# A change to a kernel

A Trainium2 kernel in raw Bass. Each change is traced through the code before it is run; then its result is given, and at the end why.

## The inputs

From the reference program:

~~~python
kernel_name = 'mk_adj_preln_d1_adj_r2_8a8af9'
_drawn_inputs = setup_inputs
def setup_inputs(seed: int=0):
    np.random.seed(seed)
    _w = jnp.asarray
    def _rec_inputs():
        import jax
        import jax.numpy as jnp
        _gk = jax.random.key(seed)
        x = -0.000929 + 1 * jax.random.normal(jax.random.fold_in(_gk, 1), (4096, 128), jnp.float32)
        _w = (1.0 + jnp.arange(4096, dtype=jnp.float32)) ** (-0.5)
        _w = _w / _w.mean()
        _pij = jnp.clip(0.00390625 * _w[:, None] * _w[None, :], 0.0, 1.0)
        _a = jax.random.uniform(jax.random.fold_in(_gk, 2), (4096, 4096)) < _pij
        _af = _a.astype(jnp.float32)
        _af = _af * jax.random.uniform(jax.random.fold_in(_gk, 3), (4096, 4096), jnp.float32, 0.05, 1)
        adj = _af
        return (x, adj)
    x, adj = _rec_inputs()
    def _L0_gnn_setup():
        import jax, jax.numpy as jnp
        import numpy as np
        N = 4096
        F_IN = 128
        F_OUT = 128
        ALPHA = 0.2
        NEG_INF = -9000000000000000.0
        def _signed_adj(key, n, p=0.002):
            r = jax.random.uniform(key, (n, n), dtype=jnp.float32)
            return jnp.where(r < p, 1.0, jnp.where(r > 1.0 - p, -1.0, 0.0)).astype(jnp.float32)
        key = jax.random.key(seed)
        k_h, k_na, k_ea, k_w, k_a = jax.random.split(key, 5)
        h = jax.random.normal(k_h, (N, F_IN), dtype=jnp.float32)
        node_adj = _signed_adj(k_na, N)
        edge_adj = _signed_adj(k_ea, N)
        lim_w = 1.414 * np.sqrt(6.0 / (F_IN + F_OUT))
        W = jax.random.uniform(k_w, (F_IN, F_OUT), dtype=jnp.float32, minval=-lim_w, maxval=lim_w)
        lim_a = 1.414 * np.sqrt(6.0 / (2 * F_OUT + 1))
        a = jax.random.uniform(k_a, (2 * F_OUT, 1), dtype=jnp.float32, minval=-lim_a, maxval=lim_a)
        return {'h': h, 'node_adj': node_adj, 'edge_adj': edge_adj, 'W': W, 'a': a}
    _L0_gnn_all = _L0_gnn_setup()
    _L0_gnn_in = {k: v for k, v in _L0_gnn_all.items() if k in ('W', 'a')}
    del _L0_gnn_all
    return {'x': x, 'adj': adj, 'L0_gnn_W': _L0_gnn_in['W'], 'L0_gnn_a': _L0_gnn_in['a']}
def setup_inputs(seed=0):
    import zlib
    import numpy as np
    out = dict(_drawn_inputs(seed))
    spreads = {}
    factors = {}
    for name, (base, spread) in spreads.items():
        noise = np.random.default_rng([zlib.crc32(name.encode()), seed]).standard_normal(out[name].shape)
        drawn = base * np.exp(spread * noise) if base else spread * noise
        out[name] = jnp.asarray(drawn.astype(out[name].dtype))
    for name, factor in factors.items():
        out[name] = (out[name] * factor).astype(out[name].dtype)
    return out
~~~

## The kernel

This version passes the check below. Lines that stand in the diff are not repeated here, as marked.

~~~python
import numpy as np
import concourse.bass as bass
# ... lines 3 to 33 stand in the diff
        stats = sb("stats", [P, T, 6])
        mv = sb("mv", [P, T, 2])
        var_eps = sb("var_eps", [P, T])
        std = sb("std", [P, T])
# ... lines 38 to 106 stand in the diff
            nc.gpsimd.memset(ones[:, :], 1.0).then_inc(const_ready, 1)
# ... lines 108 to 113 stand in the diff
            for c in range(2):
                act.dma_start(a_sb[:, c:c + 1], a[c * F:(c + 1) * F, :]).then_inc(w_loaded, 16)
            act.wait_ge(wT_done, 1)
            nc.scalar.activation(W_T[:, :], ps[:, 0, 0:F], ACT.Copy).then_inc(wT_copied, 1)
            act.wait_ge(wa_done, 1)
            nc.scalar.activation(W_aug[:, F:F + 2], ps[:, 1, 0:2], ACT.Copy).then_inc(wa_copied, 1)
            act.wait_ge(var_ready, 1)
            nc.scalar.activation(std[:, :], var_eps[:, :], ACT.Sqrt).then_inc(std_ready, 1)
            for g in range(NG):
                act.wait_ge(hT_done, g + 1)
# ... lines 124 to 137 stand in the diff
            pe.wait_ge(w_loaded, 48)
            nc.tensor.transpose(ps[:, 0, 0:F], W_aug[:, 0:F], ident[:, :]).then_inc(wT_done, 1)
            pe.wait_ge(wT_copied, 1)
            nc.tensor.matmul(ps[:, 1, 0:2], W_T[:, :], a_sb[:, :], start=True, stop=True).then_inc(wa_done, 1)
            pe.wait_ge(wa_copied, 1)
            def project(g):
                pe.wait_ge(hT_copied, g + 1)
                if g >= 2:
                    pe.wait_ge(hw_copied, g - 1)
                for k in range(GRP):
                    b = 4 + 2 * (g % 2) + k // 2
                    o = 256 * (k % 2)
                    mm = nc.tensor.matmul(ps[:, b, o:o + F + 2], hT[:, g % 2, k * P:(k + 1) * P], W_aug[:, :],
                                          start=True, stop=True)
                mm.then_inc(hw_done, 1)
            for g in range(NG):
                pe.wait_ge(xn_ready, g + 1)
                if g >= 2:
                    pe.wait_ge(hT_copied, g - 1)
                for k in range(GRP):
                    tr = nc.tensor.transpose(ps[:, 2 + g % 2, k * P:(k + 1) * P], acc[:, g * GRP + k, :], ident[:, :])
                tr.then_inc(hT_done, 1)
# ... lines 160 to 193 stand in the diff
                    last = nc.vector.bn_stats(stats[:, t, :], x_sb[:, t, :])
            link(last)
            for t in range(T):
                last = nc.vector.bn_aggr(mv[:, t, :], stats[:, t, :])
            link(last)
            nc.vector.tensor_scalar(var_eps[:, :], mv[:, :, 1], EPS, None, ALU.add).then_inc(var_ready, 1)
            v.wait_ge(std_ready, 1)
            link(nc.vector.reciprocal(rstd0[:, :], std[:, :]))
            link(nc.vector.tensor_tensor(newton[:, :], rstd0[:, :], rstd0[:, :], ALU.mult))
            link(nc.vector.tensor_tensor(newton[:, :], newton[:, :], var_eps[:, :], ALU.mult))
            link(nc.vector.tensor_scalar(newton[:, :], newton[:, :], -0.5, 1.5, ALU.mult, ALU.add))
            link(nc.vector.tensor_tensor(rstd[:, :], rstd0[:, :], newton[:, :], ALU.mult))
            for g in range(NG):
                for t in range(g * GRP, (g + 1) * GRP):
                    last = nc.vector.tensor_scalar(acc[:, t, :], x_sb[:, t, :], mv[:, t, 0:1], rstd[:, t:t + 1],
                                                   ALU.subtract, ALU.mult)
                last.then_inc(xn_ready, 1)
            for g in range(NG):
                v.wait_ge(hw_done, g + 1)
                b = 4 + 2 * (g % 2)
                src = ps[:, b:b + 2, :].rearrange("p b (h c) -> p (b h) c", h=2)
# ... lines 215 to 269 stand in the diff
    from concourse.bass_utils import run_bass_kernel_spmd as run
    nc = bacc.Bacc("TRN2", target_bir_lowering=False, num_devices=1)
    arrays, args = {}, []
    for name in _INS:
        arr = np.ascontiguousarray(inputs[name])
        arrays[f"in_{name}"] = arr
        args.append(nc.dram_tensor(f"in_{name}", arr.shape, mybir.dt.from_np(arr.dtype), kind="ExternalInput").ap())
    out = nc.dram_tensor("out_0", inputs["x"].shape, mybir.dt.float32, kind="ExternalOutput").ap()
    build(nc, *args, out)
    res = run(nc, [arrays], core_ids=[0])
    return res.results[0]["out_0"]
~~~

## The check

Each version is built for the chip and then run in the instruction-level simulator with its race detector on. The run must end, and the outputs must be finite and agree with the reference within bounds. A version can fail by a data race, a semaphore race, a deadlock, NaN or inf, wrong values, a read of memory that it has not written, or a refusal by the build. The simulator fills memory that was never written with NaN and refuses most reads of bytes that still belong to an earlier tile. The race detector takes semaphore waits and drains, with what follows from them, as order. Queue order serves between TensorE's matmuls and transposes, except in the row-tile case below; on another engine it does not order a compute instruction's write after an earlier compute instruction's read, whatever the distance. It also counts as data races, when nothing orders them, two engines on one PSUM bank and 32-partition quadrant, reads included; two matmuls from different row tiles of one tiling mode into one bank and quadrant; and two Pool instructions in which different Q7 cores both read or both write the same 16 partitions, the cores being counted from each operand's start partition. A wait on an engine's compute instruction covers its earlier compute instructions. Most reads of SBUF or PSUM bytes last written under another tensor's name are refused, padding included.

## Change 1, to the kernel above

~~~diff
--- before.py
+++ after.py
@@ -3,31 +3,90 @@
 from concourse import mybir
 from contextlib import ExitStack
 P = 128
-def build(nc, x, adj, W, a, out):
-    fp32 = mybir.dt.float32
-    ALU = mybir.AluOpType
-    ACT = mybir.ActivationFunctionType
-    AX = mybir.AxisListType
-    N, F = x.shape
-    T = N // P
-    EPS = 1e-5
-    ALPHA = 0.2
-    BIG = 2.0 ** 53
-    GRP = 4
-    XG = 8
-    x_rows = x.rearrange("(t p) f -> p t f", p=P)
-    out_rows = out.rearrange("(t p) f -> p t f", p=P)
-    adj_rows = adj.rearrange("(t p) n -> p t n", p=P)
-    with ExitStack() as ctx:
-        def sb(name, shape, dt=fp32):
-            return ctx.enter_context(nc.sbuf_tensor(name, shape, dt))
-        def sem(name):
-            return ctx.enter_context(nc.semaphore(name))
+FP32 = mybir.dt.float32
+FP32R = mybir.dt.float32r
+BF16 = mybir.dt.bfloat16
+INT32 = mybir.dt.int32
+ALU = mybir.AluOpType
+ACT = mybir.ActivationFunctionType
+AX = mybir.AxisListType
+EPS = 1e-5
+ALPHA = 0.2
+Z_LOW, Z_HIGH = 1e-18, 1e30
+CB = 8
+F_COLS, U_COLS, ONE_COL, N_COLS = slice(0, 3), slice(3, 6), 6, 7
+class Group:
+    def __init__(self, phase, q0, pairs, low, blocks):
+        self.phase, self.q0, self.pairs, self.low = phase, q0, pairs, low
+        self.first = 0 if phase == 1 else low // CB
+        self.C = blocks // CB - self.first
+        self.positions = [(h, self.first + c) for h in range(2) for c in range(self.C)]
+    def product(self, c):
+        return self.phase == 2 or c < self.low // CB
+    def transposed_slot(self, pos):
+        return pos % 3
+    def evacuated_slot(self, pos):
+        return pos % {4: 4, 3: 3, 2: 4, 1: 2}[self.C]
+    def act_masks(self):
+        if self.phase == 1:
+            return [p for p, (h, c) in enumerate(self.positions) if self.product(c)]
+        return [p for p in range(2 * self.C) if p % 2 == 0]
+def schedule(T):
+    blocks = T
+    bounds = [(0, 5, 0), (5, 4, 8), (9, 4, 16), (13, 3, 24)]
+    groups = [Group(phase, q0, pairs, low, blocks) for phase in (1, 2) for q0, pairs, low in bounds]
+    n = tile = masks = pair = 0
+    loads = [0] * (2 * blocks // CB)
+    for g in groups:
+        g.n0, g.tile0, g.masks0, g.pair0, g.loads0 = n, tile, masks, pair, list(loads)
+        n += g.pairs * 2 * g.C
+        tile += 2 * g.pairs
+        masks += g.pairs * len(g.act_masks())
+        pair += g.pairs
+        for s in range(2 * g.C):
+            loads[s] += g.pairs
+    for name, slot_of, far in (("load_gap", lambda g, p: p, 8), ("transposed_gap", Group.transposed_slot, 3),
+                               ("evacuated_gap", Group.evacuated_slot, 4)):
+        last = {}
+        for g in groups:
+            gaps = [far] * (2 * g.C)
+            for i in range(g.pairs):
+                for p in range(2 * g.C):
+                    n = g.n0 + i * 2 * g.C + p
+                    s = slot_of(g, p)
+                    if s in last:
+                        gaps[p] = min(gaps[p], n - last[s])
+                    last[s] = n
+            g.__dict__[name] = gaps
+    return groups
+def shared_tensors(nc, ctx, T, F):
+    def sb(name, shape, dt=FP32):
+        return ctx.enter_context(nc.sbuf_tensor(name, shape, dt))
+    class S:
         x_sb = sb("x_sb", [P, T, F])
         hw = sb("hw", [P, T, F])
         uv = sb("uv", [P, T, 2])
         ident = sb("ident", [P, P])
         ones = sb("ones", [P, P])
+        flag = sb("flag", [P, 1], INT32)
+    return S
+def main_path(nc, S, x, adj, W, a, out):
+    N, F = x.shape
+    T = N // P
+    CW = CB * P
+    GRP = 4
+    NG = T // GRP
+    XG = 8
+    groups = schedule(T)
+    x_rows = x.rearrange("(t p) f -> p t f", p=P)
+    out_rows = out.rearrange("(t p) f -> p t f", p=P)
+    adj_rows = adj.rearrange("(t p) n -> p t n", p=P)
+    x_sb, hw, uv, ident, ones = S.x_sb, S.hw, S.uv, S.ident, S.ones
+    with ExitStack() as ctx:
+        def sb(name, shape, dt=FP32):
+            return ctx.enter_context(nc.sbuf_tensor(name, shape, dt))
+        def sem(name):
+            return ctx.enter_context(nc.semaphore(name))
         W_aug = sb("W_aug", [P, F + 2])
         W_T = sb("W_T", [P, F])
         a_sb = sb("a_sb", [P, 2])
@@ -38,69 +97,88 @@
         rstd0 = sb("rstd0", [P, T])
         newton = sb("newton", [P, T])
         rstd = sb("rstd", [P, T])
+        hT = sb("hT", [P, 2, GRP * P])
+        u_rest = sb("u_rest", [P, 2, T])
+        loaded_rows = sb("loaded_rows", [P, 2 * T // CB, CW])
+        high = sb("high", [P, 4, CW], FP32R)
+        low = sb("low", [P, 4, CW], FP32R)
+        mask = sb("mask", [P, 4, CW], BF16)
+        scratch = sb("scratch", [P, 2, CW], BF16)
+        G_high = sb("G_high", [P, T, F], FP32R)
+        G_low = sb("G_low", [P, T, F], FP32R)
+        cols = sb("cols", [P, T, N_COLS + 1], BF16)
+        G_pair = sb("G_pair", [P, 2, F])
+        f_pair = sb("f_pair", [P, 2])
+        f_rest = sb("f_rest", [P, 2, 2])
+        f_parts = sb("f_parts", [P, 2, 3], BF16)
         acc = sb("acc", [P, T, F])
-        hT = sb("hT", [P, 2, GRP * P])
-        bcast = sb("bcast", [P, 2, N])
-        row = sb("row", [P, N])
-        t1 = sb("t1", [P, N])
-        t2 = sb("t2", [P, N])
-        prob = sb("prob", [P, N])
-        probT = acc[:, :, :].rearrange("p t f -> p (t f)")
-        diag = sb("diag", [P, 2, P])
-        part = sb("part", [P, 4])
-        e_raw = sb("e_raw", [P, T, 2])
-        e_sc = sb("e_sc", [P, T, 2])
-        stat = sb("stat", [P, 4])
-        out_t = sb("out_t", [P, F])
-        ps = ctx.enter_context(nc.psum_tensor("ps", [P, 8, 512], fp32))
+        sums = sb("sums", [P, T, N_COLS + 1])
+        e_plus = sb("e_plus", [P, T])
+        Z = sb("Z", [P, T])
+        joined = sb("joined", [P, 2, F])
+        small = sb("small", [P, 8])
+        least = sb("least", [P, 2 * T // CB])
+        least_loaded = sb("least_loaded", [P, 2 * T // CB])
+        shift = sb("shift", [P, 2])
+        check = sb("check", [P, 4, T])
+        verdict = sb("verdict", [P, 4])
+        ps = ctx.enter_context(nc.psum_tensor("ps", [P, 8, 512], FP32))
         x_loaded = [sem(f"x_loaded{g}") for g in range(T // XG)]
         w_loaded = sem("w_loaded")
+        ident_zero = sem("ident_zero")
         const_ready = sem("const_ready")
-        ident_zero = sem("ident_zero")
         wT_done = sem("wT_done")
         wT_copied = sem("wT_copied")
         wa_done = sem("wa_done")
         wa_copied = sem("wa_copied")
-        bn_done = sem("bn_done")
         var_ready = sem("var_ready")
         std_ready = sem("std_ready")
-        dve = sem("dve")
         xn_ready = sem("xn_ready")
         hT_done = sem("hT_done")
         hT_copied = sem("hT_copied")
         hw_done = sem("hw_done")
         hw_copied = sem("hw_copied")
-        g_diag = sem("g_diag")
-        g_bc = sem("g_bc")
-        g_bcc = sem("g_bcc")
-        g_row = sem("g_row")
-        g_rowused = sem("g_rowused")
-        g_dve = sem("g_dve")
-        g_t = sem("g_t")
-        g_p = sem("g_p")
-        g_q = sem("g_q")
-        g_qT = sem("g_qT")
-        g_qTc = sem("g_qTc")
-        g_prod = sem("g_prod")
-        g_out = sem("g_out")
-        g_stored = sem("g_stored")
-        NG = T // GRP
-        NG = T // GRP
+        u_ready = sem("u_ready")
+        dve_step = sem("dve_step")
+        pool_step = sem("pool_step")
+        chunk_loaded = [sem(f"chunk_loaded{s}") for s in range(2 * T // CB)]
+        transposed = sem("transposed")
+        first_read = sem("first_read")
+        act_masked = sem("act_masked")
+        evacuated = sem("evacuated")
+        multiplied = sem("multiplied")
+        tile_posted = sem("tile_posted")
+        shift_ready = sem("shift_ready")
+        f_ready = sem("f_ready")
+        G_high_ready = sem("G_high_ready")
+        G_pair_ready = sem("G_pair_ready")
+        cols_ready = sem("cols_ready")
+        G_ready = sem("G_ready")
+        row_bad = sem("row_bad")
+        all_bad = sem("all_bad")
+        stored = sem("stored")
+        FREE_LOADED, FREE_EVACUATED, FREE_SUMS, FREE_PAIR = 8, 4, 2, 1
         block = ctx.enter_context(nc.Block())
+        def pair_loop(engine, g, body, start=0):
+            if g.pairs - start == 1:
+                body(start)
+            elif g.pairs > start:
+                with engine.Fori(start, g.pairs) as i:
+                    body(i)
         @block.sync
         def _(sp):
-            for g in range(T // XG):
-                sp.dma_start(x_sb[:, g * XG:(g + 1) * XG, :],
-                             x_rows[:, g * XG:(g + 1) * XG, :]).then_inc(x_loaded[g], 16)
-            with sp.Fori(0, T) as i:
-                sp.wait_ge(g_rowused, i + 1)
-                sp.dma_start(row[:, :], adj_rows[:, bass.ds(i, 1), :].rearrange("p a n -> p (a n)")).then_inc(g_row, 16)
-            with sp.Fori(0, T) as i:
-                sp.wait_ge(g_rowused, i + 1 + T)
-                sp.dma_start(row[:, :], adj_rows[:, bass.ds(i, 1), :].rearrange("p a n -> p (a n)")).then_inc(g_row, 16)
-                sp.wait_ge(g_out, i + 1)
-                sp.dma_start(out_rows[:, bass.ds(i, 1), :], out_t[:, :].rearrange("p (a f) -> p a f", a=1)).then_inc(g_stored, 16)
-            sp.wait_ge(g_stored, 16 * T)
+            for k in range(T // XG):
+                sp.dma_start(x_sb[:, k * XG:(k + 1) * XG, :],
+                             x_rows[:, k * XG:(k + 1) * XG, :]).then_inc(x_loaded[k], 16)
+            for g in groups:
+                def body(i):
+                    for pos, (h, c) in enumerate(g.positions):
+                        n = g.n0 + i * 2 * g.C + pos
+                        sp.wait_ge(evacuated, n - g.load_gap[pos] + 1 + FREE_LOADED)
+                        sp.dma_start(loaded_rows[:, pos, :].rearrange("p (a n) -> p a n", a=1),
+                                     adj_rows[:, bass.ds((g.q0 + i) * 2 + h, 1), c * CW:(c + 1) * CW])\
+                            .then_inc(chunk_loaded[pos], 16)
+                pair_loop(sp, g, body)
         @block.gpsimd
         def _(pool):
             nc.gpsimd.memset(ident[:, :], 0.0).then_inc(ident_zero, 1)
@@ -108,6 +186,32 @@
             pool.wait_ge(ident_zero, 1)
             nc.gpsimd.affine_select(out=ident[:, :], in_=ident[:, :], compare_op=ALU.not_equal, fill=1.0,
                                     base=0, pattern=[[-1, P]], channel_multiplier=1).then_inc(const_ready, 1)
+            pool.wait_ge(tile_posted, 1 + FREE_SUMS)
+            nc.gpsimd.partition_all_reduce(shift[:, 0:1], e_plus[:, 0:1], P, bass.bass_isa.ReduceOp.max)\
+                .then_inc(pool_step, 1)
+            pool.wait_ge(pool_step, 1)
+            nc.gpsimd.tensor_scalar(shift[:, 1:2], shift[:, 0:1], -1.0, None, ALU.mult).then_inc(shift_ready, 1)
+            nc.gpsimd.memset(f_rest[:, :, :], 0.0).then_inc(cols_ready, FREE_PAIR)
+            with pool.Fori(0, T // 2) as q:
+                steps = 1 + 5 * q
+                pool.wait_ge(f_ready, q + 1)
+                pool.wait_ge(G_ready, q + FREE_PAIR)
+                nc.gpsimd.tensor_tensor(G_pair[:, :, :], hw[:, bass.ds(q * 2, 2), :],
+                                        f_pair[:, :].unsqueeze(2).to_broadcast([P, 2, F]), ALU.mult)\
+                    .then_inc(G_pair_ready, 1)
+                rest = f_pair[:, :]
+                for k in range(3):
+                    nc.gpsimd.tensor_tensor(f_parts[:, :, k], rest, ones[:, 0:2], ALU.mult).then_inc(pool_step, 1)
+                    pool.wait_ge(pool_step, steps + 2 * k + 1)
+                    if k < 2:
+                        nc.gpsimd.tensor_tensor(f_rest[:, k, :], rest, f_parts[:, :, k], ALU.subtract)\
+                            .then_inc(pool_step, 1)
+                        pool.wait_ge(pool_step, steps + 2 * k + 2)
+                        rest = f_rest[:, k, :]
+                nc.gpsimd.tensor_copy(cols[:, bass.ds(q * 2, 2), F_COLS], f_parts[:, :, :]).then_inc(cols_ready, 1)
+            pool.wait_ge(row_bad, 1)
+            nc.gpsimd.partition_all_reduce(verdict[:, 3:4], verdict[:, 2:3], P, bass.bass_isa.ReduceOp.max)\
+                .then_inc(all_bad, 1)
         @block.scalar
         def _(act):
             act.dma_start(W_aug[:, 0:F], W[:, :]).then_inc(w_loaded, 16)
@@ -124,14 +228,48 @@
                 if g >= 2:
                     act.wait_ge(hw_done, g - 1)
                 nc.scalar.activation(hT[:, g % 2, :], ps[:, 2 + g % 2, :], ACT.Relu).then_inc(hT_copied, 1)
-            with act.Fori(0, T) as i:
-                act.wait_ge(g_t, i + 1)
-                nc.scalar.activation(prob[:, :], t1[:, :], ACT.Exp, bias=stat[:, 1:2], scale=-BIG,
-                                     accum_out=stat[:, 2:3]).then_inc(g_p, 1)
-                for g in range(NG):
-                    act.wait_ge(g_qT, i * NG + g + 1)
-                    nc.scalar.activation(probT[:, g * 512:(g + 1) * 512], ps[:, g % 4, :],
-                                         ACT.Copy).then_inc(g_qTc, 1)
+            def pair(g, i, prev):
+                for pos, (h, c) in enumerate(g.positions):
+                    n = g.n0 + i * 2 * g.C + pos
+                    t = g.transposed_slot(pos)
+                    s = g.evacuated_slot(pos)
+                    src = ps[:, 2 * t:2 * t + 2, :].rearrange("p b n -> p (b n)")
+                    act.wait_ge(transposed, n + 1)
+                    act.wait_ge(multiplied, n - g.evacuated_gap[pos] + 1 + FREE_EVACUATED)
+                    if not g.product(c):
+                        nc.scalar.activation(mask[:, s, :], src, ACT.Sign).then_inc(first_read, 1)
+                    else:
+                        nc.scalar.activation(high[:, s, :], src, ACT.Copy).then_inc(first_read, 1)
+                        if pos in g.act_masks():
+                            act.wait_ge(first_read, n + 1)
+                            nc.scalar.activation(mask[:, s, :], high[:, s, :].bitcast(FP32), ACT.Sign)\
+                                .then_inc(act_masked, 1)
+                    if pos == min(3, 2 * g.C - 1) and prev is not None and prev.phase == 1:
+                        q = g.pair0 + i - 1
+                        act.wait_ge(tile_posted, 2 * q + 2 + FREE_SUMS)
+                        act.wait_ge(shift_ready, 1)
+                        act.wait_ge(cols_ready, q + FREE_PAIR)
+                        nc.scalar.activation(f_pair[:, :], e_plus[:, bass.ds(q * 2, 2)], ACT.Exp,
+                                             bias=shift[:, 1:2]).then_inc(f_ready, 1)
+                        act.wait_ge(f_ready, q + 1)
+                        for k in range(2):
+                            done = nc.scalar.activation(G_high[:, bass.ds(q * 2 + k, 1), :],
+                                                        hw[:, bass.ds(q * 2 + k, 1), :], ACT.Copy,
+                                                        scale=f_pair[:, k:k + 1])
+                        done.then_inc(G_high_ready, 1)
+                    if pos == min(2, 2 * g.C - 1) and prev is not None and prev.phase == 2:
+                        store(g.pair0 + i - 1)
+            def store(q):
+                act.wait_ge(tile_posted, 2 * q + 2 + FREE_SUMS)
+                t = 2 * q - T
+                act.dma_start(out_rows[:, bass.ds(t, 2), :], acc[:, bass.ds(t, 2), :]).then_inc(stored, 16)
+            prev = None
+            for g in groups:
+                pair(g, 0, prev)
+                pair_loop(act, g, lambda i: pair(g, i, g), start=1)
+                prev = g
+            store(T - 1)
+            act.wait_ge(stored, 16 * (T // 2))
         @block.tensor
         def _(pe):
             pe.wait_ge(const_ready, 2)
@@ -160,34 +298,84 @@
                 if g >= 1:
                     project(g - 1)
             project(NG - 1)
-            for r in range(2):
-                with pe.Fori(0, T) as i:
-                    pe.wait_ge(g_diag, i + 1 + r * T)
-                    for c in range(2):
-                        mm = nc.tensor.matmul(ps[:, c, 0:P], ones[:, :], diag[:, c, :], start=True, stop=True)
-                    mm.then_inc(g_bc, 1)
-            with pe.Fori(0, T) as i:
-                pe.wait_ge(g_q, i + 1)
-                for g in range(NG):
-                    if g >= 4:
-                        pe.wait_ge(g_qTc, i * NG + g - 3)
-                    for k in range(GRP):
-                        b = g * GRP + k
-                        tr = nc.tensor.transpose(ps[:, g % 4, k * P:(k + 1) * P], t2[:, b * P:(b + 1) * P], ident[:, :])
-                    tr.then_inc(g_qT, 1)
-                pe.wait_ge(g_qTc, i * NG + NG)
-                for b in range(T):
-                    mm = nc.tensor.matmul(ps[:, 5, 0:F], probT[:, b * P:(b + 1) * P], hw[:, b, :],
-                                          start=b == 0, stop=b == T - 1)
-                mm.then_inc(g_prod, 1)
+            pe.wait_ge(hw_copied, NG)
+            pe.wait_ge(u_ready, 1)
+            def transpose_chunk(n, pos, slot, gap, loads):
+                pe.wait_ge(chunk_loaded[pos], 16 * loads)
+                pe.wait_ge(evacuated, n - gap + 1 + FREE_LOADED)
+                for k in range(CB):
+                    tr = nc.tensor.transpose(ps[:, 2 * slot + k // 4, (k % 4) * P:(k % 4 + 1) * P],
+                                             loaded_rows[:, pos, k * P:(k + 1) * P], ident[:, :])
+                tr.then_inc(transposed, 1)
+            def multiply_chunk(g, i, pos):
+                h, c = g.positions[pos]
+                n = g.n0 + i * 2 * g.C + pos
+                s = g.evacuated_slot(pos)
+                first, last = c == g.first, pos in (g.C - 1, 2 * g.C - 1)
+                if first:
+                    pe.wait_ge(tile_posted, g.tile0 + 2 * i + h + 1)
+                if not g.product(c):
+                    pe.wait_ge(first_read, n + 1)
+                else:
+                    pe.wait_ge(evacuated, n + 1 + FREE_LOADED)
+                    if pos in g.act_masks():
+                        k = g.act_masks().index(pos)
+                        pe.wait_ge(act_masked, g.masks0 + i * len(g.act_masks()) + k + 1)
+                    pe.wait_ge(G_ready, CB // 2 * (c + 1) + FREE_PAIR)
+                    pe.wait_ge(cols_ready, CB // 2 * (c + 1) + FREE_PAIR)
+                for k in range(CB):
+                    b = c * CB + k
+                    at = slice(k * P, (k + 1) * P)
+                    parts = []
+                    if g.product(c):
+                        for left, right in ((high, G_high), (high, G_low), (low, G_high)):
+                            parts.append((ps[:, 6 + h, 0:F], left[:, s, at], right[:, b, :]))
+                    if g.phase == 2:
+                        used = F_COLS
+                    else:
+                        used = slice(0 if g.product(c) else U_COLS.start, N_COLS)
+                    parts.append((ps[:, 6 + h, F + used.start:F + used.stop], mask[:, s, at], cols[:, b, used]))
+                    for j, (o, left, right) in enumerate(parts):
+                        mm = nc.tensor.matmul(o, left, right, start=first and k == 0 and j == 0,
+                                              stop=last and k == CB - 1, skip_group_check=True)
+                mm.then_inc(multiplied, 1)
+            multiplied_start = nc.tensor.matmul(ps[:, 0, 0:1], ident[:, :], ident[:, 0:1], start=True, stop=True)
+            multiplied_start.then_inc(multiplied, FREE_EVACUATED)
+            g = groups[0]
+            for pos in range(2):
+                transpose_chunk(pos, pos, pos, g.transposed_gap[pos], 1)
+            for k, g in enumerate(groups):
+                after = groups[k + 1] if k + 1 < len(groups) else g
+                width = 2 * g.C
+                def body(i, ahead=True):
+                    for pos in range(width):
+                        p = pos + 2
+                        if p < width:
+                            transpose_chunk(g.n0 + i * width + p, p, g.transposed_slot(p), g.transposed_gap[p],
+                                            g.loads0[p] + i + 1)
+                        elif ahead:
+                            p -= width
+                            transpose_chunk(g.n0 + (i + 1) * width + p, p, g.transposed_slot(p),
+                                            min(g.transposed_gap[p], after.transposed_gap[p]), g.loads0[p] + i + 2)
+                        multiply_chunk(g, i, pos)
+                if k + 1 < len(groups):
+                    pair_loop(pe, g, body)
+                else:
+                    with pe.Fori(0, g.pairs - 1) as i:
+                        body(i)
+                    body(g.pairs - 1, ahead=False)
         @block.vector
         def _(v):
-            n = 0
-            def link(ins):
-                nonlocal n
-                n += 1
-                ins.then_inc(dve, 1)
-                v.wait_ge(dve, n)
+            steps = [0]
+            def link(ins, step=None):
+                if step is None:
+                    steps[0] += 1
+                    step = steps[0]
+                ins.then_inc(dve_step, 1)
+                v.wait_ge(dve_step, step)
+            nc.vector.memset(least[:, :], 0.0).then_inc(evacuated, FREE_LOADED)
+            nc.vector.memset(least_loaded[:, :], 0.0)
+            nc.vector.memset(cols[:, :, ONE_COL], 1.0)
             for g in range(T // XG):
                 v.wait_ge(x_loaded[g], 16)
                 for t in range(g * XG, (g + 1) * XG):
@@ -215,55 +403,261 @@
                 nc.vector.tensor_copy(hw[:, g * GRP:(g + 1) * GRP, :], src[:, :, 0:F])
                 nc.vector.tensor_copy(uv[:, g * GRP:(g + 1) * GRP, :], src[:, :, F:F + 2]).then_inc(hw_copied, 1)
             v.wait_ge(hw_copied, NG)
-            m = [0]
-            def glink(ins, i, K, j):
-                ins.then_inc(g_dve, 1)
-                v.wait_ge(g_dve, m[0] + i * K + j)
-            def broadcast(src, r):
+            rest = uv[:, :, 0]
+            for k in range(3):
+                part = cols[:, :, U_COLS.start + k]
+                copied = nc.vector.tensor_copy(part, rest)
+                if k < 2:
+                    link(copied)
+                    link(nc.vector.tensor_tensor(u_rest[:, k, :], rest, part, ALU.subtract))
+                    rest = u_rest[:, k, :]
+                else:
+                    copied.then_inc(u_ready, 1)
+            nc.vector.memset(small[:, 0:1], 0.0).then_inc(tile_posted, FREE_SUMS)
+            nc.vector.memset(small[:, 1:2], 0.0).then_inc(G_ready, FREE_PAIR)
+            step0 = steps[0]
+            def post(g, i, h):
+                tile = g.tile0 + 2 * i + h
+                bank = 6 + h
+                last_chunk = g.n0 + i * 2 * g.C + (h + 1) * g.C
+                v.wait_ge(multiplied, last_chunk + FREE_EVACUATED)
+                if g.phase == 1:
+                    step = step0 + tile
+                    t = bass.ds(tile, 1)
+                    used = slice(0 if g.low else U_COLS.start, N_COLS)
+                    if g.low:
+                        nc.vector.tensor_copy(acc[:, t, :], ps[:, bank:bank + 1, 0:F])
+                    nc.vector.tensor_copy(sums[:, t, used], ps[:, bank:bank + 1, F + used.start:F + used.stop])
+                    link(nc.vector.tensor_reduce(small[:, h:h + 1], ps[:, bank, F + U_COLS.start:F + U_COLS.stop],
+                                                 AX.X, ALU.add), step + 1)
+                    nc.vector.scalar_tensor_tensor(e_plus[:, t], small[:, h:h + 1], ALPHA, small[:, h:h + 1],
+                                                   ALU.mult, ALU.max).then_inc(tile_posted, 1)
+                else:
+                    row = tile - T
+                    step = step0 + T + 4 * row
+                    t = bass.ds(row, 1)
+                    f_sums = ps[:, bank:bank + 1, F + F_COLS.start:F + F_COLS.stop]
+                    parts = small[:, 4:7].unsqueeze(1)
+                    if g.low:
+                        link(nc.vector.tensor_tensor(parts, f_sums, sums[:, t, F_COLS], ALU.add), step + 1)
+                    else:
+                        link(nc.vector.tensor_copy(parts, f_sums), step + 1)
+                    link(nc.vector.tensor_reduce(Z[:, t], small[:, 4:7], AX.X, ALU.add), step + 2)
+                    link(nc.vector.tensor_scalar(small[:, 2:3], Z[:, t], Z_LOW, None, ALU.max), step + 3)
+                    source = ps[:, bank:bank + 1, 0:F]
+                    if g.low:
+                        nc.vector.tensor_tensor(joined[:, h:h + 1, :], source, acc[:, t, :], ALU.add)
+                        source = joined[:, h:h + 1, :]
+                    link(nc.vector.reciprocal(small[:, 3:4], small[:, 2:3]), step + 4)
+                    nc.vector.scalar_tensor_tensor(acc[:, t, :].rearrange("p a f -> p (a f)"),
+                                                   source.rearrange("p a f -> p (a f)"), small[:, 3:4],
+                                                   x_sb[:, t, :].rearrange("p a f -> p (a f)"),
+                                                   ALU.mult, ALU.add).then_inc(tile_posted, 1)
+            def pair(g, i, prev):
+                for pos, (h, c) in enumerate(g.positions):
+                    n = g.n0 + i * 2 * g.C + pos
+                    t = g.transposed_slot(pos)
+                    s = g.evacuated_slot(pos)
+                    src = ps[:, 2 * t:2 * t + 2, :].rearrange("p b n -> p (b n)")
+                    v.wait_ge(first_read, n + 1)
+                    if not g.product(c):
+                        v.wait_ge(evacuated, n + FREE_LOADED - 1)
+                        nc.vector.tensor_scalar(scratch[:, pos % 2, :], src, 1.0, least[:, pos:pos + 1], ALU.mult, ALU.min,
+                                                accum_out=least[:, pos:pos + 1]).then_inc(evacuated, 1)
+                    else:
+                        if g.phase == 1:
+                            v.wait_ge(evacuated, n + FREE_LOADED - 1)
+                            nc.vector.tensor_scalar(scratch[:, pos % 2, :], loaded_rows[:, pos, :], 1.0,
+                                                    least_loaded[:, pos:pos + 1], ALU.mult, ALU.min,
+                                                    accum_out=least_loaded[:, pos:pos + 1])
+                        elif pos not in g.act_masks():
+                            nc.vector.tensor_scalar(mask[:, s, :], high[:, s, :].bitcast(FP32), 0.0, None, ALU.is_gt)
+                        nc.vector.tensor_tensor(low[:, s, :], src, high[:, s, :].bitcast(FP32), ALU.subtract)\
+                            .then_inc(evacuated, 1)
+                    if pos == 0 and prev is not None:
+                        post_of(prev, g, i)
+                    if pos == g.C:
+                        post(g, i, 0)
+                    if pos == min(5, 2 * g.C - 1) and prev is not None and prev.phase == 1:
+                        q = g.pair0 + i - 1
+                        v.wait_ge(G_pair_ready, q + 1)
+                        v.wait_ge(G_high_ready, q + 1)
+                        nc.vector.tensor_tensor(G_low[:, bass.ds(q * 2, 2), :], G_pair[:, :, :],
+                                                G_high[:, bass.ds(q * 2, 2), :].bitcast(FP32),
+                                                ALU.subtract).then_inc(G_ready, 1)
+            def post_of(prev, g, i):
+                if prev is g:
+                    post(g, i - 1, 1)
+                else:
+                    post(prev, prev.pairs - 1, 1)
+            prev = None
+            for g in groups:
+                pair(g, 0, prev)
+                pair_loop(v, g, lambda i: pair(g, i, g), start=1)
+                prev = g
+            post(g, g.pairs - 1, 1)
+            steps[0] = step0 + T + 4 * T
+            everything = least_loaded[:, :]
+            nc.vector.tensor_tensor(everything, least[:, :], least_loaded[:, :], ALU.min)
+            link(nc.vector.tensor_scalar(check[:, 0, :], Z[:, :], Z_LOW, None, ALU.is_ge))
+            nc.vector.tensor_scalar(check[:, 1, :], Z[:, :], Z_HIGH, None, ALU.is_le)
+            nc.vector.tensor_scalar(check[:, 2, :], sums[:, :, ONE_COL], 0.0, None, ALU.is_gt)
+            link(nc.vector.tensor_reduce(verdict[:, 0:1], everything, AX.X, ALU.min))
+            nc.vector.tensor_scalar(verdict[:, 1:2], verdict[:, 0:1], 0.0, None, ALU.is_lt)
+            link(nc.vector.tensor_tensor(check[:, 3, :], check[:, 0, :], check[:, 1, :], ALU.mult))
+            link(nc.vector.tensor_tensor(check[:, 0, :], check[:, 2, :], check[:, 3, :], ALU.is_gt))
+            link(nc.vector.tensor_reduce(verdict[:, 0:1], check[:, 0, :], AX.X, ALU.max))
+            nc.vector.tensor_tensor(verdict[:, 2:3], verdict[:, 0:1], verdict[:, 1:2], ALU.max).then_inc(row_bad, 1)
+            v.wait_ge(all_bad, 1)
+            link(nc.vector.tensor_copy(S.flag[:, :], verdict[:, 3:4]))
+def general_path(nc, S, adj, out):
+    N = adj.shape[0]
+    T, F = S.hw.shape[1], S.hw.shape[2]
+    BIG = 2.0 ** 53
+    GRP = 4
+    NG = T // GRP
+    hw, uv, x_sb, ident, ones = S.hw, S.uv, S.x_sb, S.ident, S.ones
+    out_rows = out.rearrange("(t p) f -> p t f", p=P)
+    adj_rows = adj.rearrange("(t p) n -> p t n", p=P)
+    with ExitStack() as ctx:
+        def sb(name, shape, dt=FP32):
+            return ctx.enter_context(nc.sbuf_tensor(name, shape, dt))
+        def sem(name):
+            return ctx.enter_context(nc.semaphore(name))
+        bcast = sb("bcast", [P, 2, N])
+        row = sb("row", [P, N])
+        t1 = sb("t1", [P, N])
+        t2 = sb("t2", [P, N])
+        prob = sb("prob", [P, N])
+        probT = sb("probT", [P, N])
+        diag = sb("diag", [P, 2, P])
+        part = sb("part", [P, 4])
+        e_raw = sb("e_raw", [P, T, 2])
+        e_sc = sb("e_sc", [P, T, 2])
+        stat = sb("stat", [P, 4])
+        out_t = sb("out_t", [P, F])
+        gps = ctx.enter_context(nc.psum_tensor("gps", [P, 8, 512], FP32))
+        g_diag = sem("g_diag")
+        g_bc = sem("g_bc")
+        g_bcc = sem("g_bcc")
+        g_row = sem("g_row")
+        g_rowused = sem("g_rowused")
+        g_dve = sem("g_dve")
+        g_t = sem("g_t")
+        g_p = sem("g_p")
+        g_q = sem("g_q")
+        g_qT = sem("g_qT")
+        g_qTc = sem("g_qTc")
+        g_prod = sem("g_prod")
+        g_out = sem("g_out")
+        g_stored = sem("g_stored")
+        block = ctx.enter_context(nc.Block())
+        def flagged(engine):
+            return engine.value_load(S.flag[0:1, 0:1], min_val=0, max_val=1)
+        @block.sync
+        def _(sp):
+            with sp.If(flagged(sp)):
+                with sp.Fori(0, T) as i:
+                    sp.wait_ge(g_rowused, i + 1)
+                    sp.dma_start(row[:, :], adj_rows[:, bass.ds(i, 1), :].rearrange("p a n -> p (a n)")).then_inc(g_row, 16)
+                with sp.Fori(0, T) as i:
+                    sp.wait_ge(g_rowused, i + 1 + T)
+                    sp.dma_start(row[:, :], adj_rows[:, bass.ds(i, 1), :].rearrange("p a n -> p (a n)")).then_inc(g_row, 16)
+                    sp.wait_ge(g_out, i + 1)
+                    sp.dma_start(out_rows[:, bass.ds(i, 1), :], out_t[:, :].rearrange("p (a f) -> p a f", a=1)).then_inc(g_stored, 16)
+                sp.wait_ge(g_stored, 16 * T)
+        @block.scalar
+        def _(act):
+            with act.If(flagged(act)):
+                with act.Fori(0, T) as i:
+                    act.wait_ge(g_t, i + 1)
+                    nc.scalar.activation(prob[:, :], t1[:, :], ACT.Exp, bias=stat[:, 1:2], scale=-BIG,
+                                         accum_out=stat[:, 2:3]).then_inc(g_p, 1)
+                    for g in range(NG):
+                        act.wait_ge(g_qT, i * NG + g + 1)
+                        nc.scalar.activation(probT[:, g * 512:(g + 1) * 512], gps[:, g % 4, :],
+                                             ACT.Copy).then_inc(g_qTc, 1)
+        @block.tensor
+        def _(pe):
+            with pe.If(flagged(pe)):
+                for r in range(2):
+                    with pe.Fori(0, T) as i:
+                        pe.wait_ge(g_diag, i + 1 + r * T)
+                        for c in range(2):
+                            mm = nc.tensor.matmul(gps[:, c, 0:P], ones[:, :], diag[:, c, :], start=True, stop=True)
+                        mm.then_inc(g_bc, 1)
+                with pe.Fori(0, T) as i:
+                    pe.wait_ge(g_q, i + 1)
+                    for g in range(NG):
+                        if g >= 4:
+                            pe.wait_ge(g_qTc, i * NG + g - 3)
+                        for k in range(GRP):
+                            b = g * GRP + k
+                            tr = nc.tensor.transpose(gps[:, g % 4, k * P:(k + 1) * P], t2[:, b * P:(b + 1) * P], ident[:, :])
+                        tr.then_inc(g_qT, 1)
+                    pe.wait_ge(g_qTc, i * NG + NG)
+                    for b in range(T):
+                        mm = nc.tensor.matmul(gps[:, 5, 0:F], probT[:, b * P:(b + 1) * P], hw[:, b, :],
+                                              start=b == 0, stop=b == T - 1)
+                    mm.then_inc(g_prod, 1)
+        @block.vector
+        def _(v):
+            with v.If(flagged(v)):
+                m = [0]
+                def glink(ins, i, K, j):
+                    ins.then_inc(g_dve, 1)
+                    v.wait_ge(g_dve, m[0] + i * K + j)
+                def broadcast(src, r):
+                    with v.Fori(0, T) as i:
+                        glink(nc.vector.tensor_copy(part[:, 0:2], src[:, bass.ds(i, 1), :].rearrange("p a c -> p (a c)")), i, 2, 1)
+                        for c in range(2):
+                            d = nc.vector.tensor_scalar(diag[:, c, :], ident[:, :], part[:, c:c + 1], None, ALU.mult)
+                        d.then_inc(g_diag, 1)
+                        v.wait_ge(g_bc, i + 1 + r * T)
+                        glink(nc.vector.tensor_copy(bcast[:, :, bass.ds(i * P, P)], gps[:, 0:2, 0:P]), i, 2, 2)
+                    m[0] += 2 * T
+                broadcast(uv, 0)
+                nc.vector.memset(part[:, :], 0.0).then_inc(g_rowused, 1)
                 with v.Fori(0, T) as i:
-                    glink(nc.vector.tensor_copy(part[:, 0:2], src[:, bass.ds(i, 1), :].rearrange("p a c -> p (a c)")), i, 2, 1)
-                    for c in range(2):
-                        d = nc.vector.tensor_scalar(diag[:, c, :], ident[:, :], part[:, c:c + 1], None, ALU.mult)
-                    d.then_inc(g_diag, 1)
-                    v.wait_ge(g_bc, i + 1 + r * T)
-                    glink(nc.vector.tensor_copy(bcast[:, :, bass.ds(i * P, P)], ps[:, 0:2, 0:P]), i, 2, 2)
-                m[0] += 2 * T
-            broadcast(uv, 0)
-            nc.vector.memset(part[:, :], 0.0).then_inc(g_rowused, 1)
-            with v.Fori(0, T) as i:
-                v.wait_ge(g_row, i * 16 + 16)
-                for k, (cmp, c) in enumerate(((ALU.is_gt, 0), (ALU.is_lt, 1), (ALU.is_lt, 0), (ALU.is_gt, 1))):
-                    last = nc.vector.scalar_tensor_tensor(t1[:, :], row[:, :], 0.0, bcast[:, c, :], cmp, ALU.mult,
-                                                          accum_out=part[:, k:k + 1])
-                    if k < 3:
-                        glink(last, i, 5, k + 1)
-                last.then_inc(g_rowused, 1)
-                v.wait_ge(g_rowused, i + 2)
-                glink(nc.vector.tensor_reduce(stat[:, 0:2], part[:, :].rearrange("p (s k) -> p s k", k=2), AX.X, ALU.add), i, 5, 4)
-                glink(nc.vector.scalar_tensor_tensor(e_raw[:, bass.ds(i, 1), :].rearrange("p a c -> p (a c)"), stat[:, 0:2], ALPHA,
-                                                     stat[:, 0:2], ALU.mult, ALU.max), i, 5, 5)
-            m[0] += 5 * T
-            glink(nc.vector.tensor_scalar(e_sc[:, :, :], e_raw[:, :, :], 1.0 / BIG, None, ALU.mult), 0, 0, 1)
-            m[0] += 1
-            broadcast(e_sc, 1)
-            with v.Fori(0, T) as i:
-                v.wait_ge(g_row, i * 16 + 16 + 16 * T)
-                nc.vector.scalar_tensor_tensor(t1[:, :], row[:, :], 0.0, bcast[:, 0, :], ALU.is_le, ALU.subtract)
-                glink(nc.vector.scalar_tensor_tensor(t2[:, :], row[:, :], 0.0, bcast[:, 1, :], ALU.is_ge, ALU.subtract), i, 5, 1)
-                glink(nc.vector.tensor_tensor(t1[:, :], t1[:, :], t2[:, :], ALU.min), i, 5, 2)
-                glink(nc.vector.tensor_reduce(stat[:, 0:1], t1[:, :], AX.X, ALU.min), i, 5, 3)
-                nc.vector.tensor_scalar(stat[:, 1:2], stat[:, 0:1], BIG, None, ALU.mult).then_inc(g_t, 1)
-                v.wait_ge(g_p, i + 1)
-                nc.vector.tensor_tensor(t2[:, :], prob[:, :], row[:, :], ALU.mult).then_inc(g_q, 1)
-                v.wait_ge(g_q, i + 1)
-                glink(nc.vector.reciprocal(stat[:, 3:4], stat[:, 2:3]), i, 5, 4)
-                glink(nc.vector.tensor_copy(part[:, 0:1], stat[:, 3:4]), i, 5, 5)
-                nc.vector.memset(part[:, 1:2], 0.0).then_inc(g_rowused, 1)
-                v.wait_ge(g_prod, i + 1)
-                nc.vector.scalar_tensor_tensor(out_t[:, :], ps[:, 5, 0:F], stat[:, 3:4],
-                                               x_sb[:, bass.ds(i, 1), :].rearrange("p a f -> p (a f)"),
-                                               ALU.mult, ALU.add).then_inc(g_out, 1)
-                v.wait_ge(g_stored, i * 16 + 16)
+                    v.wait_ge(g_row, i * 16 + 16)
+                    for k, (cmp, c) in enumerate(((ALU.is_gt, 0), (ALU.is_lt, 1), (ALU.is_lt, 0), (ALU.is_gt, 1))):
+                        last = nc.vector.scalar_tensor_tensor(t1[:, :], row[:, :], 0.0, bcast[:, c, :], cmp, ALU.mult,
+                                                              accum_out=part[:, k:k + 1])
+                        if k < 3:
+                            glink(last, i, 5, k + 1)
+                    last.then_inc(g_rowused, 1)
+                    v.wait_ge(g_rowused, i + 2)
+                    glink(nc.vector.tensor_reduce(stat[:, 0:2], part[:, :].rearrange("p (s k) -> p s k", k=2), AX.X, ALU.add), i, 5, 4)
+                    glink(nc.vector.scalar_tensor_tensor(e_raw[:, bass.ds(i, 1), :].rearrange("p a c -> p (a c)"), stat[:, 0:2], ALPHA,
+                                                         stat[:, 0:2], ALU.mult, ALU.max), i, 5, 5)
+                m[0] += 5 * T
+                glink(nc.vector.tensor_scalar(e_sc[:, :, :], e_raw[:, :, :], 1.0 / BIG, None, ALU.mult), 0, 0, 1)
+                m[0] += 1
+                broadcast(e_sc, 1)
+                with v.Fori(0, T) as i:
+                    v.wait_ge(g_row, i * 16 + 16 + 16 * T)
+                    nc.vector.scalar_tensor_tensor(t1[:, :], row[:, :], 0.0, bcast[:, 0, :], ALU.is_le, ALU.subtract)
+                    glink(nc.vector.scalar_tensor_tensor(t2[:, :], row[:, :], 0.0, bcast[:, 1, :], ALU.is_ge, ALU.subtract), i, 5, 1)
+                    glink(nc.vector.tensor_tensor(t1[:, :], t1[:, :], t2[:, :], ALU.min), i, 5, 2)
+                    glink(nc.vector.tensor_reduce(stat[:, 0:1], t1[:, :], AX.X, ALU.min), i, 5, 3)
+                    nc.vector.tensor_scalar(stat[:, 1:2], stat[:, 0:1], BIG, None, ALU.mult).then_inc(g_t, 1)
+                    v.wait_ge(g_p, i + 1)
+                    nc.vector.tensor_tensor(t2[:, :], prob[:, :], row[:, :], ALU.mult).then_inc(g_q, 1)
+                    v.wait_ge(g_q, i + 1)
+                    glink(nc.vector.reciprocal(stat[:, 3:4], stat[:, 2:3]), i, 5, 4)
+                    glink(nc.vector.tensor_copy(part[:, 0:1], stat[:, 3:4]), i, 5, 5)
+                    nc.vector.memset(part[:, 1:2], 0.0).then_inc(g_rowused, 1)
+                    v.wait_ge(g_prod, i + 1)
+                    nc.vector.scalar_tensor_tensor(out_t[:, :], gps[:, 5, 0:F], stat[:, 3:4],
+                                                   x_sb[:, bass.ds(i, 1), :].rearrange("p a f -> p (a f)"),
+                                                   ALU.mult, ALU.add).then_inc(g_out, 1)
+                    v.wait_ge(g_stored, i * 16 + 16)
+def build(nc, x, adj, W, a, out):
+    N, F = x.shape
+    with ExitStack() as ctx:
+        S = shared_tensors(nc, ctx, N // P, F)
+        main_path(nc, S, x, adj, W, a, out)
+        general_path(nc, S, adj, out)
 _INS = ['x', 'adj', 'L0_gnn_W', 'L0_gnn_a']
 def kernel(**inputs):
     import concourse.bacc as bacc
~~~

### Trace

1. The diff, hunk by hunk.
 - Module head: constants move out of `build`; `Group`, `schedule` and `shared_tensors` are new (`x_sb`, `hw`, `uv`, `ident`, `ones`, `flag`).
 - Tensors: `row`, `t1`, `t2`, `prob` and others leave the main part. `loaded_rows`, `high`, `low`, `mask`, `G_high`, `G_low`, `cols`, `sums`, `small` and others enter it.
 - Semaphores: the `g_*` set moves to `general_path`. `chunk_loaded[8]`, `transposed`, `first_read`, `act_masked`, `evacuated`, `multiplied`, `tile_posted`, `f_ready`, `G_ready`, `cols_ready` and others are new.
 - sync: x loads, then column-chunk loads of adj into eight slots.
 - gpsimd: shift by all-reduce, `G_pair`, bf16 parts into `cols`, final all-reduce.
 - scalar: evacuation, masks, `f_pair`, `G_high`, stores.
 - tensor: transposes into banks 0-5, products into banks 6 and 7.
 - vector: splits `uv`, subtracts for `low`, posts tiles, makes `G_low`, sets the verdict and `S.flag`.
 - `general_path`: the old algorithm under `If(flagged(...))`, with `gps`; `build` calls both parts.

2. Schedule with T = 32, CB = 8. Phase 1 has `first` = 0, so C = 4 in all four groups, with 5, 4, 4, 3 pairs. Phase 2 has C = 4, 3, 2, 1. Phase 1 takes 16 pairs × 8 = 128 chunks; phase 2 takes 40 + 24 + 16 + 6 = 86. The first phase 2 group has n0 = 128, pair0 = 16, tile0 = 32, width 8 and positions (0,0)..(0,3),(1,0)..(1,3).

3. Space in the main part: `x_sb`, `hw`, `acc`, `G_high`, `G_low`, `high`, `low` at 16 KiB each make 112; `loaded_rows` 32, `mask` 8, `scratch` 4, `hT` 4, and a few KiB more. That is about 165 KiB, far under 208. The general part is smaller. PSUM is one 8-bank tensor in each.

4. Loads. sync waits `evacuated, n - load_gap + 1 + 8`; for n = 0..7 with gap 8 that is 1..8, met by the memset of `least`, which adds 8. For n = 8, 9 is needed, so chunk 0 has been evacuated. PE waits `16 * loads` per slot: the ahead case of the last pair needs `loads0 + pairs + 1`, which is the next group's first load. This closes.

5. Could transposes overwrite unread PSUM? For width 8, slots are 0,1,2,0,1,2,0,1, and position 0 next reuses the slot of position 6, gap 2. T(n+2) then waits for evacuation of n, whose transpose preceded it. For width 4, position 0 has gap 1: T(n+2) needs evacuation of n+1, whose transpose was already issued. VectorE evacuates only after `v.wait_ge(first_read, n + 1)`, so ScalarE and VectorE do not share the bank at once. This closes.

6. Accumulation in banks 6 and 7. `start=first and k == 0 and j == 0` gives one start per tile. The Trainium skill's PSUM page says that a start clears the bits of the whole bank over the quadrants written, so the later column ranges overwrite on first touch and then add. In group 0 columns F..F+2 are not written, and `used` starts at `U_COLS.start` there. Reuse of the bank waits `tile_posted >= tile + 1`, meaning tile − 2 is posted. This closes.

7. `small` and `least`. `small[:, 3:4]` is read by an unlinked `scalar_tensor_tensor`, and the next row writes it only after links 1 to 3 of that row, which cover the earlier instruction. `least[:, pos]` at chunk n waits `evacuated >= n + 7`, so chunk n − 2 is done; the slot's last write is eight chunks back. `dve_step` counts one per phase 1 tile and four per phase 2 row, as `step0 + T + 4 * row` assumes.

8. Pool. Each pair increments `pool_step` five times, matching `1 + 5 * q`. ScalarE rewrites `f_pair` only after `cols_ready >= q + 1`, so the previous copy and its earlier reads are done. `G_pair` waits `G_ready >= q + 1`. No two cores share partitions here. This closes.

9. Is G available when a product asks for it? PE waits `pe.wait_ge(G_ready, CB // 2 * (c + 1) + FREE_PAIR)`: chunk c needs 4(c+1) + 1. VectorE adds 1 by memset and 1 per pair q, at `pos == min(5, 2 * g.C - 1)` of pair q + 1. Group 1 of phase 1 begins at pair 5 and asks c = 0, value 5, meaning pairs 0..3; pair 3 is done during pair 4. Group 2 begins at pair 9 and asks 9, pairs 0..7, done during pair 8. Group 3 begins at pair 13 and asks 13, pairs 0..11, done during pair 12. All of phase 1 closes.

10. The same question for the first pair of phase 2 (q = 16). All four chunks are products. Position 2 (c = 2) needs 13, met. Position 3 (c = 3) needs 17, meaning pair 15 as well. Its increment is on VectorE during pair 16 at position 5, since `prev.phase == 1` and q = 16 + 0 − 1 = 15. So M(131) waits for VectorE's position 5 (chunk 133).

11. Can VectorE reach position 5 before M(131)? PE issues T(133) before M(131), as the transposes run two ahead, and ScalarE's chunk 133 needs only M(129). ScalarE makes `f_pair` at position 3, after tile 31 is posted at VectorE's position 0, so `f_ready`, `G_high_ready` and `G_pair_ready` can follow.

 On VectorE, however, position 4 comes first: `if pos == g.C: post(g, i, 0)`, with g.C = 4. That post opens with `v.wait_ge(multiplied, last_chunk + FREE_EVACUATED)`, where last_chunk = 128 + 0 + 1 × 4 = 132. The wait is for 136. `multiplied` starts at 4 and gains one per chunk, so 136 means chunks 0..131 are done, M(131) included.

12. The cycle: PE stands at M(131) on `G_ready >= 17` with `G_ready` at 16. VectorE stands in the post of tile 32 on `multiplied >= 136` with `multiplied` at 135. The instruction that brings `G_ready` to 17 lies behind that wait on VectorE's queue, and nobody else increments `G_ready`. PE's matmuls after its wait cannot run, and no other instruction increments `multiplied`. Could a larger slack hide it? `FREE_PAIR` is 1 and already counted; the memset supplies exactly that one. So there is none.

13. Remaining places, briefly. Last group, C = 1: posts at positions 0 and 1 need only chunks already issued, so they hold. `general_path` reuses the space of freed tensors after the first `Block`; what the block's end and the release of a semaphore do is not in the printed lines, and the run does not get that far.

14. Weighing: phase 1 traces clean on slots, banks and counts, and no operand stands out as illegal. Steps 10 to 12 give a circular wait on every schedule and for any input, at the first pair of phase 2. The forecast is a hang with PE on `G_ready` and VectorE on `multiplied`; a build refusal or an unseen race before it is the lesser possibility.

Verdict before the run: it deadlocks (chance of passing: 4 in 100).

### Result

The version deadlocked.

~~~text
DeadlockException: Deadlock detected!
simulate(): machine quiescent with 13 timeline(s) still parked — deadlock:
  Core 0: DVE waits for PE, PE waits for DVE.
  The program has branches, so an instruction said to be still to come may never run.
  Core 0: DVE is stuck at I-4979 (TensorCopy, kernel.py:444): multiplied (Sem133) is 135 and must be >= 136. PE I-2970 (Matmult, kernel.py:339) adds 1 on each pass of its loop, and PE is stuck in that loop at I-3088; 21 more instructions would add to it.
  Core 0: PE is stuck at I-3088 (EventSemaphore, just before kernel.py:339): G_ready (Sem140) is 16 and must be >= 17. DVE I-4993 (TensorTensor, kernel.py:485) would add 1, but comes 8 instructions after I-4979, where DVE i
~~~

## Trying a fix

Steps 10 to 12 found it: VectorE's `multiplied` is 135, needing 136; PE's `G_ready` is 16, needing 17. The `G_low` block must precede the post at position 4. Position 3 suffices, because ScalarE makes `G_high` there without needing chunk 131's product.

~~~diff
--- before.py
+++ after.py
@@ -479,5 +479,5 @@
                     if pos == g.C:
                         post(g, i, 0)
-                    if pos == min(5, 2 * g.C - 1) and prev is not None and prev.phase == 1:
+                    if pos == min(3, 2 * g.C - 1) and prev is not None and prev.phase == 1:
                         q = g.pair0 + i - 1
                         v.wait_ge(G_pair_ready, q + 1)
~~~

`G_ready` reaches 17 after chunk 131 is evacuated and before the wait for 136. ScalarE's position 3 needs only the transpose of chunk 131, issued before product 129, and tile 31, posted at VectorE's position 0. Pool needs `G_ready` at 16, already there. Counts and space stay unchanged. Phase 2's shorter groups trace clean; races there, values and the second block remain the risk. Chance of passing: 77 in 100.

The patched version passed the check.

The run confirms that the pair 15 step now completes and that the later phase 2 groups end without a reported race; the patched version was not run on a chip. It does not show `general_path` taken. ScalarE's position 3 also waits for the product of chunk 127, for `shift_ready` and for `cols_ready` at 16; none of these needs product 131. The patch cures the fault and keeps the whole change. It gives up evacuating the chunks of positions 4 and 5 before the `G_low` waits. By the same counts, delaying the post of the groups with C = 4 past position 5 would also mend it (not run).

## Why change 1 failed

The fault is one of queue order: VectorE takes its queue in order, so an increment behind a wait cannot help to meet that wait. The rule comes from the engine's in-order queue and from the count that the code asks of the other engine. Before the change these lines had no such cycle: there was no `G_low`, and the products read `hw` directly, after all of it had been copied.

A chip would hang too, since the code's two waits are circular; the Trainium skill's page on hangs names unsatisfiable waits as a cause (not run).

The trace in hindsight. Steps 10 to 12 decided it, and they hold. Step 13 leaves open what the block's end and the release of a semaphore do. The patched version ran to its end, so the slot and bank counts of the later phase 2 groups held in that run. The pass does not show whether the body under `If(flagged(...))` ran, so it proves nothing of that path. The trace named no second fault, and none showed.

To carry over. When a pipelined loop moves from one phase to the next, take the first trip of the new phase and check, for each engine, that an increment the other engine awaits is not issued after a wait on that engine's own stalled work.
